# A change to a kernel

A Trainium2 kernel in raw Bass. Each change is traced through the code before it is run; then its result is given, and at the end why.

## The inputs

From the reference program:

~~~python
kernel_name = 'mk_conv_seq_d2_conv_nhwc64_3f072b'
~~~

The reference program's inputs, by name, type and shape:

~~~text
x: float32 [2, 256, 64, 64]
L0_conv_w_theta: float32 [128, 256]
L0_conv_b_theta: float32 [128]
L0_conv_w_phi: float32 [128, 256]
L0_conv_b_phi: float32 [128]
L0_conv_w_g: float32 [128, 256]
L0_conv_b_g: float32 [128]
L0_conv_w_out: float32 [256, 128]
L0_conv_b_out: float32 [256]
L1_conv_norm1_g: float32 [256]
L1_conv_norm1_b: float32 [256]
L1_conv_qkv_w: float32 [768, 256]
L1_conv_qkv_b: float32 [768]
L1_conv_rpb_table: float32 [225, 8]
L1_conv_proj_w: float32 [256, 256]
L1_conv_proj_b: float32 [256]
L1_conv_gaze_w: float32 [9, 9, 1, 256]
L1_conv_gaze_b: float32 [256]
L1_conv_norm2_g: float32 [256]
L1_conv_norm2_b: float32 [256]
L1_conv_fc1_w: float32 [1024, 256]
L1_conv_fc1_b: float32 [1024]
L1_conv_fc2_w: float32 [256, 1024]
L1_conv_fc2_b: float32 [256]
~~~

## The kernel

This version passes the check below. Parts that the changes do not touch are left out, as marked.

~~~python
from contextlib import ExitStack
import concourse.bass as bass
from concourse import mybir
F32 = mybir.dt.float32
BF16 = mybir.dt.bfloat16
ALU = mybir.AluOpType
ACT = mybir.ActivationFunctionType
X = mybir.AxisListType.X
P = 128
B, C, H, W = 2, 256, 64, 64
PIX = H * W
CH = C // 2
KT = C // P
LK = CH * H
HALF = W
CHUNK = 512
ROWS = CHUNK // W
CHUNKS = PIX // CHUNK
GROUP = 512
QT = GROUP // P
GROUPS = LK // GROUP
UNITS = LK // (2 * P)
MAXCH = QT * LK // 512
KCH = LK // 512
TURNS = UNITS // 4 - 1
VX = 2 * W + 1
# ... lines 27 to 33 left out
PADW = W + GK - 1
# ... lines 35 to 40 left out
VEC = {}
_n = 0
for _name, _w in (("b_g", 1), ("b_out", KT), ("norm1_g", KT), ("norm1_b", KT), ("qkv_b", 3 * KT), ("proj_b", KT),
                  ("gaze_b", KT), ("norm2_g", KT), ("norm2_b", KT), ("fc1_b", FT), ("fc2_b", KT)):
    VEC[_name] = _n
    _n += _w
NVEC = _n
def nonlocal_part(nc, x, wqk, bqk, wg, wout, vec, ident, x1):
    with ExitStack() as ctx:
# ... lines 50 to 56 left out
        wout_sb = sb("wout_sb", [P, C])
        vec_sb = sb("vec_sb1", [P, NVEC])
        ident_sb = sb("ident_sb1", [P, P])
        x_ring = sb("x_ring", [P, 2, KT, ROWS, 2, W])
        proj = sb("proj", [P, 2, 2, 2 * CH])
        q1 = sb("q1", [P, LK], BF16)
        q2 = sb("q2", [P, LK], BF16)
# ... lines 64 to 66 left out
        probs = sb("probs", [P, 2, 2 * GROUP])
        p_high = sb("p_high", [P, 4, 2 * GROUP], BF16)
        p_low = sb("p_low", [P, 4, 2 * GROUP], BF16)
        chunk_max = sb("chunk_max", [P, KCH, QT])
        qmax = sb("qmax", [P, QT])
        neg_max = sb("neg_max", [P, QT])
        rden = sb("rden", [P, QT])
        o_high = sb("o_high", [P, QT * W])
        o_low = sb("o_low", [P, QT * W])
        o_grp = sb("o_grp", [P, QT * W])
        x_res = sb("x_res", [P, KT, QT * W])
        y = sb("y", [P, KT, QT * W])
        sT = ctx.enter_context(nc.psum_tensor("sT", [P, 2, 2, 512], F32))
        s_max = ctx.enter_context(nc.psum_tensor("s_max", [P, 2, 512], F32))
        acc = ctx.enter_context(nc.psum_tensor("acc", [P, 2, 512], F32))
        shift_ps, out_ps = s_max[:, 0], s_max[:, 1]
        weights_landed = sem("weights_landed")
        x_landed = [sem("x_landed0"), sem("x_landed1")]
        qk_projected = sem("qk_projected")
        qk_biased = sem("qk_biased")
        high_done = sem("high_done")
        split_done = sem("split_done")
        g_projected = sem("g_projected")
        g_high = sem("g_high")
        g_ready = sem("g_ready")
        kl_zeroed = sem("kl_zeroed")
        max_scored = sem("max_scored")
        max_free = sem("max_free")
        qmax_done = sem("qmax_done")
        neg_ready = sem("neg_ready")
        row_done = sem("row_done")
        row_high = sem("row_high")
        shift_ready = sem("shift_ready")
        scored = sem("scored")
        probs_ready = sem("probs_ready")
        high_ready = sem("high_ready")
        low_ready = sem("low_ready")
        low_ready2 = sem("low_ready2")
        pv_done = sem("pv_done")
        rden_done = sem("rden_done")
        normed = sem("normed")
        out_projected = sem("out_projected")
        res_landed = sem("res_landed")
        y_ready = sem("y_ready")
        y_stored = sem("y_stored")
        LOADS = 6
        block = ctx.enter_context(nc.Block())
        @block.sync
        def _(sp):
            for dst, src in ((wqk_sb[:], wqk.rearrange("(k p) o -> p k o", p=P)), (bqk_sb[:], bqk),
# ... lines 117 to 130 stand in the diff
                        :, :, bass.ts(g, QT * W)]).then_inc(res_landed, 16)
                    sp.wait_ge(y_ready, b * GROUPS + g + 2)
                    sp.dma_start(x1[b].rearrange("(k p) n -> p k n", p=P)[:, :, bass.ts(g, QT * W)],
                                 y[:]).then_inc(y_stored, 16)
            sp.wait_ge(y_stored, 16 * (B * GROUPS + 1))
        @block.tensor
        def _(pe):
            def score_max(n, t, kc, buf):
                pe.wait_ge(max_free, n + 1)
                nc.tensor.matmul(s_max[:, buf], q1[:, bass.ts(t, P)], kh[:, bass.ts(kc, 512)], start=True,
                                 stop=True).then_inc(max_scored, 1)
            def score_t(unit, g, u, buf, free):
                if free:
                    pe.wait_ge(high_ready, unit - 1)
                qs = bass.ts(g, GROUP)
                for k in range(2):
                    ks = bass.ts(2 * u + k, P)
                    nc.tensor.matmul(sT[:, buf, k], kh[:, ks], q1[:, qs], start=True, stop=False)
                    last = nc.tensor.matmul(sT[:, buf, k], kl[:, ks], q2[:, qs], start=False, stop=True)
                last.then_inc(scored, 1)
            def weigh(unit, u, buf, first=False):
                for k, low in enumerate((low_ready, low_ready2)):
                    pe.wait_ge(low, unit + 1)
                    for t in range(QT):
                        out = acc[:, t // 2, (t % 2) * VX:(t % 2 + 1) * VX]
                        cols = slice(k * GROUP + t * P, k * GROUP + (t + 1) * P)
                        nc.tensor.matmul(out, p_high[:, buf, cols], g_sb[:, 2 * u + k, :],
                                         start=first and k == 0 and t % 2 == 0, stop=False, skip_group_check=True)
                        last = nc.tensor.matmul(out[:, 0:W + 1], p_low[:, buf, cols], g_sb[:, 2 * u + k, 0:W + 1],
                                                start=False, stop=False, skip_group_check=True)
                last.then_inc(pv_done, 1)
            def shift_rows(grp):
                pe.wait_ge(neg_ready, grp + 2)
                for t in range(QT):
# ... lines 165 to 187 stand in the diff
                        score_t(u0 + u + 1, g, u + 1, (j + 1) % 2, True)
                        if ahead:
                            for c in (2 * j, 2 * j + 1):
                                score_max(n0 + 8 * i + 8 + c, (g + 1) * QT + c % QT, 2 * i + 2 + c // QT, c % 2)
                        weigh(u0 + u - 1, u - 1, (j + 1) % 4)
                score_t(u0 + UNITS - 1, g, UNITS - 1, 1, True)
                weigh(u0 + UNITS - 3, UNITS - 3, 1)
                if ahead:
# ... lines 196 to 206 stand in the diff
                    for k in range(2):
                        chunk = b * CHUNKS + 2 * i + k
                        pe.wait_ge(x_landed[k], 64 * (b * (CHUNKS // 2) + i) + 64)
                        for hh in range(ROWS // 2):
                            if hh >= 2:
                                pe.wait_ge(qk_biased, chunk * 4 + hh)
                            else:
                                pe.wait_ge(qk_biased, chunk * 4 + 1)
                            for j in range(2):
                                row = 2 * hh + j
                                for kt in range(KT):
                                    xs = x_ring[:, k, kt, row].rearrange("p c w -> p (c w)")
                                    last = nc.tensor.matmul(sT[:, hh % 2, 0, j * 2 * CH:(j + 1) * 2 * CH], xs,
                                                            wqk_sb[:, kt], start=kt == 0, stop=kt == KT - 1)
                            last.then_inc(qk_projected, 1)
                        pe.wait_ge(g_ready, chunk + 1)
                        for kt in range(KT):
                            last = nc.tensor.matmul(s_max[:, 0], wg_sb[:, kt], x_ring[:, k, kt, :, 0], start=kt == 0,
                                                    stop=kt == KT - 1)
                        last.then_inc(g_projected, 1)
                with pe.Fori(0, MAXCH // 8) as i:
                    pe.wait_ge(split_done, (b + 1) * CHUNKS * 4 + 1)
                    pe.wait_ge(g_ready, (b + 1) * CHUNKS + 1)
                    pe.wait_ge(y_ready, b * GROUPS + 1)
# ... lines 231 to 239 stand in the diff
            def exponent(unit, buf, reused, reused_high):
                act.wait_ge(scored, unit + 1)
                if reused:
                    act.wait_ge(low_ready, unit - 1)
                    act.wait_ge(low_ready2, unit - 1)
                src = sT[:, buf % 2].rearrange("p k n -> p (k n)")
                nc.scalar.activation(probs[:, buf % 2], src, ACT.Exp).then_inc(probs_ready, 1)
                if reused_high:
                    act.wait_ge(pv_done, unit - 3)
                nc.scalar.activation(p_high[:, buf], src, ACT.Exp).then_inc(high_ready, 1)
            with act.Fori(0, B) as b:
                with act.Fori(0, CHUNKS) as c:
                    chunk = b * CHUNKS + c
                    for hh in range(ROWS // 2):
                        act.wait_ge(qk_biased, chunk * 4 + hh + 2)
                        pr = proj[:, hh % 2]
                        cols = bass.ds(c * ROWS * CH + hh * 2 * CH, 2 * CH)
                        def two(t, lo=0, hi=P):
                            return t[lo:hi, cols].rearrange("p (r o) -> p r o", r=2)
# ... lines 259 to 265 stand in the diff
                    u0 = (b * GROUPS + g) * UNITS
                    for u in range(4):
                        exponent(u0 + u, u, u >= 2, False)
                    with act.Fori(0, TURNS) as i:
                        for k in range(4):
                            exponent(u0 + 4 * i + 4 + k, k, True, True)
        @block.gpsimd
# ... lines 273 to 278 stand in the diff
                    pool.wait_ge(high_ready, 4 * i + buf + 1)
                    nc.gpsimd.tensor_tensor(p_low[:, buf, GROUP:], probs[:, buf % 2, GROUP:], p_high[:, buf, GROUP:],
                                            ALU.subtract).then_inc(low_ready2, 1)
        @block.vector
        def _(dve):
            def maximum(n0, c, buf):
                dve.wait_ge(max_scored, n0 + c + 1)
                nc.vector.tensor_reduce(chunk_max_flat[:, bass.ds(c, 1)], s_max[:, buf], X,
                                        ALU.max).then_inc(max_free, 1)
            def low_probs(unit, buf):
                dve.wait_ge(high_ready, unit + 1)
                nc.vector.tensor_tensor(p_low[:, buf, 0:GROUP], probs[:, buf % 2, 0:GROUP], p_high[:, buf, 0:GROUP],
                                        ALU.subtract).then_inc(low_ready, 1)
            def negate(grp):
                dve.wait_ge(max_free, 2 + (grp + 1) * MAXCH)
                dve.wait_ge(neg_ready, grp + 1)
# ... lines 295 to 316 stand in the diff
                    for j in range(4):
                        low_probs(u0 + 4 * i + 1 + j, (j + 1) % 4)
                        for c in (2 * j, 2 * j + 1):
                            look(8 * i + 8 + c, c % 2)
                low_probs(u0 + UNITS - 3, 1)
                if ahead:
# ... lines 323 to 330 stand in the diff
                    return a.rearrange("p (b t w) -> p b t w", b=2, t=2)
                for bank in range(2):
                    last = nc.vector.reciprocal(rden[:, 2 * bank:2 * bank + 2].unsqueeze(2), outs[:, bank, :, W:W + 1])
                last.then_inc(rden_done, 1)
                dve.wait_ge(rden_done, 3 * grp + 1)
                scale = tiles(rden[:]).to_broadcast([P, 2, 2, W])
                nc.vector.tensor_tensor(tiles(o_low[:]), outs[:, :, :, W + 1:VX], scale, ALU.mult).then_inc(rden_done, 1)
# ... lines 338 to 351 stand in the diff
            nc.vector.memset(chunk_max[:, 1], 0.0).then_inc(max_free, 1)
            nc.vector.memset(g_sb[:, :, W:W + 1], 1.0)
            nc.vector.memset(kl[HALF:P, :].bitcast(F32), 0.0).then_inc(kl_zeroed, 1)
            dve.wait_ge(kl_zeroed, 1)
            nc.vector.memset(kl[HALF:HALF + 1, :], 1.0)
            nc.vector.memset(kl[HALF + 32:HALF + 33, :], 1.0)
            with dve.Fori(0, B) as b:
                nc.vector.memset(q2[HALF:P, :].bitcast(F32), 0.0)
                with dve.Fori(0, CHUNKS) as c:
                    chunk = b * CHUNKS + c
                    def bias(hh):
                        dve.wait_ge(split_done, chunk * 4 + (hh if hh >= 2 else 1))
                        dve.wait_ge(qk_projected, chunk * 4 + hh + 1)
                        nc.vector.tensor_tensor(proj[:, hh % 2], sT[:, hh % 2, 0].rearrange("p (r o) -> p r o", r=2),
                                                bqk_sb[:].unsqueeze(1).to_broadcast([P, 2, 2 * CH]),
                                                ALU.add).then_inc(qk_biased, 1)
                    def low(hh):
                        dve.wait_ge(high_done, chunk * 4 + hh + 1)
                        cols = bass.ds(c * ROWS * CH + hh * 2 * CH, 2 * CH)
                        pr = proj[:, hh % 2]
                        ql = q1[HALF:P, cols].rearrange("p (r o) -> p r o", r=2)
                        nc.vector.tensor_tensor(ql, pr[HALF:P, :, 0:CH], ql, ALU.subtract)
                        nc.vector.tensor_tensor(kl[0:HALF, cols].rearrange("p (r o) -> p r o", r=2),
                                                pr[0:HALF, :, CH:2 * CH],
                                                kh[0:HALF, cols].rearrange("p (r o) -> p r o", r=2),
                                                ALU.subtract).then_inc(split_done, 1)
                    bias(0)
                    bias(1)
                    low(0)
                    bias(2)
                    low(1)
                    bias(3)
                    low(2)
                    low(3)
                    dve.wait_ge(g_high, chunk + 1)
                    rows = g_sb[:, bass.ts(c, ROWS)]
                    nc.vector.scalar_tensor_tensor(rows[:, :, W + 1:VX], s_max[:, 0].rearrange("p (r w) -> p r w", w=W),
                                                   vec_sb[:, VEC["b_g"]:VEC["b_g"] + 1], rows[:, :, 0:W],
                                                   ALU.add, ALU.subtract).then_inc(g_ready, 1)
                with dve.Fori(0, MAXCH // 2) as i:
# ... lines 392 to 401 stand in the diff
            return ctx.enter_context(nc.sbuf_tensor("window_" + name, shape, dt))
        def sem(name):
            return ctx.enter_context(nc.semaphore("window_" + name))
        PAIRS = CHUNK // P
        qkvw_sb = sb("qkvw_sb", [P, KT, 3 * C])
        bv_sb = sb("bv_sb", [P, C])
        rpb_sb = sb("rpb_sb", [P, HP * WS * WS])
        vec_sb = sb("vec_sb2", [P, NVEC])
        ident_sb = sb("ident_sb2", [P, P])
        mean_w = sb("mean_w", [P, P])
        eps = sb("eps", [P, 1])
        x_in = sb("x_in", [P, 2, KT, CHUNK])
        xc = sb("xc", [P, KT, CHUNK])
        sq = sb("sq", [P, KT, CHUNK])
        std = sb("std", [P, CHUNK])
        rstd = sb("rstd", [P, CHUNK])
        xh = sb("xh", [P, KT, CHUNK])
        xn = sb("xn", [P, KT, CHUNK])
        qm = sb("qm", [P, KT, 2, W // WS, 2, WS * WS])
        qb4 = sb("qb4", [P, KT])
        k_sb = sb("k_sb", [P, KT, CHUNK])
        vt = sb("vt", [P, 2, 4, C])
        att = sb("att", [P, PAIRS, CHUNK])
        amax = sb("amax", [P, PAIRS, NH])
        den = sb("den", [P, PAIRS, NH])
        rden = sb("rden2", [P, PAIRS, NH])
        attT = sb("attT", [P, 2, CHUNK])
        o_sb = sb("o_sb", [P, 2, KT, CHUNK])
        def bank(name):
            return ctx.enter_context(nc.psum_tensor("window_" + name, [P, 512], F32))
        pj = [bank("pj0"), bank("pj1")]
        sc = [bank("sc0"), bank("sc1")]
        tp = [bank("tp0"), bank("tp1")]
        ob = [bank("ob0"), bank("ob1")]
        weights_landed = sem("weights_landed2")
        setup_done = sem("setup_done")
        x_landed = [sem("xin_landed0"), sem("xin_landed1")]
        mean_done = sem("mean_done")
        centered = sem("centered")
# ... lines 441 to 467 left out
        TILES = B * CHUNKS
        def v(name, kt=0):
            return vec_sb[:, VEC[name] + kt:VEC[name] + kt + 1]
        def win(t):
            return t.rearrange("p (c r s) -> p r c s", c=W // WS, r=WS)
# ... lines 473 to 478 left out
        def _(sp):
            for dst, src in ((vec_sb[:], vec), (qkvw_sb[:], qkvw.rearrange("(k p) o -> p k o", p=P)), (bv_sb[:], bv),
                             (rpb_sb[:], rpb), (ident_sb[:], ident)):
                sp.dma_start(dst, src).then_inc(weights_landed, 16)
            def load(b, i, k):
                sp.dma_start(x_in[:, k], x1[b].rearrange("(k p) n -> p k n", p=P)[
                    :, :, bass.ts(i, CHUNK)]).then_inc(x_landed[k], 16)
            def pair(b, i, following):
                for k in range(2):
                    n = b * CHUNKS + 2 * i + k
                    if following:
                        sp.wait_ge(centered, n + 2)
                        load(following[0], 2 * following[1] + k, k)
                    sp.wait_ge(vt_ready, n * 2 + 4)
                    rows = v_img[b].rearrange("q (r i) (s c) n -> i c r s q n", i=WS, c=WS)[bass.ds(2 * i + k, 1)]
                    for c in range(W // WS):
                        half = slice(64 * (c % 2), 64 * (c % 2) + 64)
                        for q in range(4):
                            sp.dma_start(rows[0, c, :, :, q], vt[half, k, c // 2, 64 * q:64 * q + 64]).then_inc(
                                v_stored[k], 16)
            load(0, 0, 0)
            load(0, 1, 1)
            for b in range(B):
                with sp.Fori(0, CHUNKS // 2 - 1) as i:
                    pair(b, i, (b, i + 1))
                pair(b, CHUNKS // 2 - 1, (b + 1, 0) if b + 1 < B else None)
            for k in range(2):
                sp.wait_ge(v_stored[k], 16 * 32 * (TILES // 2) + 1)
                sp.wait_ge(o_stored[k], 16 * (TILES // 2) + 1)
        @block.gpsimd
        def _(pool):
            for s, free in ((centered, 1), (scaled, 1), (xn_ready, 1), (vt_ready, 2), (o_copied, 1), (att_biased, 2),
                            (transposed, PAIRS), (attT_ready, 2), (attended, 2), (v_stored[0], 1), (v_stored[1], 1),
                            (o_stored[0], 1), (o_stored[1], 1)):
                pool.sem_inc(s, free)
            with pool.Fori(0, TILES) as n:
# ... lines 515 to 530 left out
        def _(pe):
            def mean(j, k):
                pe.wait_ge(x_landed[k], 16 * (j + 1))
# ... lines 534 to 541 left out
            def qkv(n):
# ... lines 543 to 548 left out
                for ct in range(KT):
                    project(pj[ct], ct * P)
                for ct in range(KT):
                    project(tp[ct], C + ct * P)
# ... lines 553 to 575 left out
            def weigh(n, k, p):
                pe.wait_ge(attT_ready, n * PAIRS + p + 3)
                if p == 0:
                    pe.wait_ge(o_copied, n + 1)
                pe.sem_inc(weighing, 1)
                for w in range(2):
                    for h in range(NH):
                        r = h % 4
                        col = (p * KT + h // 4) * 64
                        last = nc.tensor.matmul(ob[w][32 * r:32 * r + 32, col:col + 64],
                                                vt[64 * w:64 * w + 64, k, p, v_col(h):v_col(h) + HD],
                                                attT[64 * w:64 * w + 64, p % 2, h * 64:(h + 1) * 64],
                                                start=True, stop=True)
                last.then_inc(attended, 1)
            def chunk(n, k, following):
                for ct in range(KT):
                    pe.wait_ge(q_ready[ct], n + 1)
                    pe.wait_ge(k_ready[ct], n + 1)
# ... lines 594 to 604 left out
                weigh(n, k, 0)
                turn(n, 2)
                weigh(n, k, 1)
                turn(n, 3)
                weigh(n, k, 2)
                weigh(n, k, 3)
# ... lines 611 to 617 left out
            with pe.Fori(0, TILES // 2 - 1) as j:
                chunk(2 * j, 0, j)
                chunk(2 * j + 1, 1, j + 1)
            chunk(TILES - 2, 0, TILES // 2 - 1)
            chunk(TILES - 1, 1, None)
        @block.scalar
        def _(act):
# ... lines 625 to 652 left out
            def outputs(n, j, k):
# ... lines 654 to 662 left out
                act.dma_start(o_att.rearrange("b i (k p) n -> (b i) p k n", p=P)[bass.ds(n, 1)].squeeze(0),
                              o_sb[:, k]).then_inc(o_stored[k], 16)
            def chunk(n, j, k, following):
# ... lines 666 to 688 left out
            with act.Fori(0, TILES // 2 - 1) as j:
                for k in range(2):
                    chunk(2 * j + k, j, k, True)
            chunk(TILES - 2, TILES // 2 - 1, 0, True)
            chunk(TILES - 1, TILES // 2 - 1, 1, False)
        @block.vector
        def _(dve):
# ... lines 696 to 709 left out
            def queries_keys_values(n, j, k):
                dve.wait_ge(projected, n * SLOTS + 2)
                for r in range(4):
                    rows = slice(32 * r, 32 * r + 32)
                    last = nc.vector.tensor_scalar(qm_head(rows, 1, r), pj[1][rows, :].rearrange(
                        "p (c t) -> p c t", c=WS), SCALE, qb4[rows, 1:2], ALU.mult, ALU.add)
                last.then_inc(q_ready[1], 1)
                dve.wait_ge(projected, n * SLOTS + 4)
                nc.vector.tensor_scalar(k_sb[:, 1], tp[1][:], v("qkv_b", 3), None, ALU.add).then_inc(k_ready[1], 1)
                dve.wait_ge(v_stored[k], 16 * 32 * j + 1)
                for h in range(2):
                    dve.wait_ge(projected, n * SLOTS + 5 + h)
                    nc.vector.tensor_tensor(vt[:, k, 2 * h:2 * h + 2], pj[h][:].rearrange("p (q c) -> p q c", q=2),
                                            bv_sb[:].unsqueeze(1).to_broadcast([P, 2, C]),
                                            ALU.add).then_inc(vt_ready, 1)
            def by_window(a):
                return a.rearrange("p (h w m) -> p h w m", h=HP, w=2)
            def bias_and_max(n, p):
                dve.wait_ge(att_scored, n * PAIRS + p + 1)
                dve.wait_ge(transposed, n * PAIRS + p + 1)
                nc.vector.tensor_tensor(by_window(att[:, p]), by_window(sc[p % 2][:]),
                                        rpb_sb[:].rearrange("p (h m) -> p h m", h=HP).unsqueeze(2)
                                        .to_broadcast([P, HP, 2, WS * WS]), ALU.add).then_inc(att_biased, 1)
# ... lines 733 to 735 left out
            def denominators(n, p):
                dve.wait_ge(exped, n * PAIRS + p + 1)
                nc.vector.tensor_reduce(den[:, p], att[:, p].rearrange("p (g m) -> p g m", g=NH),
                                        X, ALU.add).then_inc(den_done, 1)
                dve.wait_ge(den_done, n * PAIRS + p + 1)
                nc.vector.reciprocal(rden[:, p], den[:, p]).then_inc(rden_done, 1)
            def chunk(n, k, following):
# ... lines 743 to 759 left out
            nc.vector.tensor_scalar(qb4[:], vec_sb[:, VEC["qkv_b"]:VEC["qkv_b"] + KT], SCALE, None,
# ... lines 761 to 765 left out
            with dve.Fori(0, TILES // 2 - 1) as j:
                chunk(2 * j, 0, j)
                chunk(2 * j + 1, 1, j + 1)
            chunk(TILES - 2, 0, TILES // 2 - 1)
            chunk(TILES - 1, 1, None)
def conv_part(nc, v_img, taps, gz):
    with ExitStack() as ctx:
# ... lines 773 to 776 left out
        v_sb = sb("v_sb", [P, 2, B, PADW, 2 * QC])
        band = sb("band", [P, BANDS, KT, 4, GE, H])
        v_ch = sb("v_ch", [P, 2, KT, 4, B, PADW])
        conv = [ctx.enter_context(nc.psum_tensor(f"conv{k}", [P, 4, B * W], F32)) for k in range(2)]
# ... lines 781 to 791 left out
        def _(sp):
            with sp.Fori(0, GROUPS8 // BANDS) as t:
                for s in range(BANDS):
                    sp.wait_ge(convolved, t * BANDS + s + 1)
                    for kt in range(KT):
                        for half in range(2):
                            line = taps[bass.ds(kt * P + (t * BANDS + s) * 4, 1), half, 0:1]
                            src = bass.AP(tensor=line.tensor, offset=line.offset,
                                          ap=[[1, H], [2 * LINE, 4 * GE], [1, H]])
                            sp.dma_start(band[64 * half:64 * half + 64, s, kt].rearrange("p c e h -> p (c e) h"),
                                         src).then_inc(band_landed[s], 16)
        @block.gpsimd
        def _(pool):
            for s, n in ((convolved, BANDS), (gz_copied, 2)):
                pool.sem_inc(s, n)
# ... lines 807 to 809 left out
        def _(act):
            def load(q):
                for b in range(B):
                    for half in range(2):
                        at = GK // 2 - half
                        act.dma_start(v_sb[64 * half:64 * half + 64, q % 2, b, at:at + W],
                                      v_img[b, q]).then_inc(v_landed[q % 2], 16)
            act.wait_ge(padding_done, 2)
            load(0)
            load(1)
            for q in range(4):
                act.wait_ge(v_landed[q % 2], 64 * (q // 2 + 1))
                with act.Fori(0, PERQ // 2) as j:
                    for s in range(2):
                        act.wait_ge(convolved, q * PERQ + 2 * j + s + BANDS - 1)
                        for kt in range(KT):
                            src = v_sb[:, q % 2, :, :, kt * QC:(kt + 1) * QC].rearrange("p b w c -> p c (b w)")
                            last = nc.scalar.activation(v_ch[:, s, kt].rearrange("p c b w -> p c (b w)"),
                                                        src[:, bass.ds(8 * j + 4 * s, 4)], ACT.Identity)
                        last.then_inc(v_split, 1)
                if q + 2 < 4:
                    act.wait_ge(v_split, (q + 1) * PERQ)
                    load(q + 2)
        @block.tensor
        def _(pe):
            with pe.Fori(0, GROUPS8 // BANDS) as t:
                for s in range(BANDS):
# ... lines 837 to 840 left out
                    pe.sem_inc(convolving, 1)
                    for c in range(4):
                        for kt in range(KT):
                            for e in range(GE):
                                last = nc.tensor.matmul(conv[s % 2][64 * kt:64 * kt + 64, c],
                                                        band[:, s, kt, c, e], v_ch[:, s % 2, kt, c, :, 2 * e:2 * e + W],
# ... lines 847 to 849 left out
        def _(dve):
            with dve.Fori(0, GROUPS8 // 2) as j:
                for s in range(2):
                    dve.wait_ge(convolved, 2 * j + s + 1 + BANDS)
                    nc.vector.tensor_copy(gz[:, bass.ds(8 * j + 4 * s, 4)], conv[s][:]).then_inc(gz_copied, 1)
def turn_part(nc, gz, o_att, flip, osum):
    with ExitStack() as ctx:
# ... lines 857 to 862 left out
        N = B * W // 4
        block = ctx.enter_context(nc.Block())
        @block.sync
        def _(sp):
            sp.dma_start(flip_sb[:], flip).then_inc(flip_landed, 16)
            for b in range(B):
                for kt in range(KT):
                    sp.dma_start(osum[:, kt, b * PIX:(b + 1) * PIX].rearrange("p (i n) -> p i n", i=CHUNKS),
# ... lines 871 to 882 left out
        def _(dve):
            dve.wait_ge(o_landed, 16 * B * KT)
            for n in range(N):
                b, w = divmod(4 * n, W)
                dve.wait_ge(turned_done, n + 1)
                for kt in range(KT):
                    o = osum[:, kt, b * PIX:(b + 1) * PIX].rearrange("p (i r w) -> p w r i", i=WS, r=WS)[:, w:w + 4]
                    last = nc.vector.tensor_tensor(o, turned[n % 4][:, :, kt].rearrange("p w (r i) -> p w r i", i=WS),
                                                   o, ALU.add)
                last.then_inc(added, 1)
def mlp_part(nc, x1, osum, projw, fc1w, fc2w, vec, out):
    with ExitStack() as ctx:
# ... lines 895 to 901 left out
        vec_sb = sb("vec_sb2", [P, NVEC])
        mean_w = sb("mean_w", [P, P])
        eps = sb("eps", [P, 1])
        x_in = sb("x_in", [P, 2, KT, CHUNK])
        xc = sb("xc", [P, KT, CHUNK])
        sq = sb("sq", [P, KT, CHUNK])
        std = sb("std", [P, CHUNK])
        rstd = sb("rstd", [P, CHUNK])
        xh = sb("xh", [P, KT, CHUNK])
        xn = sb("xn", [P, 2, KT, CHUNK])
        x2 = sb("x2", [P, 2, KT, CHUNK])
        hid = sb("hid", [P, FT, CHUNK])
        y = sb("y2", [P, KT, CHUNK])
# ... lines 915 to 922 left out
        x_landed = [sem("xin_landed0"), sem("xin_landed1")]
# ... lines 924 to 931 left out
        out_projected = sem("out_projected2")
# ... lines 933 to 936 left out
        y_ready = sem("y_ready2")
        y_stored = sem("y_stored2")
        LOADS = 4
        def v(name, kt=0):
            return vec_sb[:, VEC[name] + kt:VEC[name] + kt + 1]
        def o_rows(kt, n):
            return osum[:, kt].rearrange("p (i r s c) -> p i r c s", i=B * CHUNKS, r=WS, s=WS)[
                :, bass.ds(n, 1)].squeeze(1)
        block = ctx.enter_context(nc.Block())
        @block.sync
        def _(sp):
            for dst, src in ((vec_sb[:], vec), (projw_sb[:], projw.rearrange("(k p) o -> p k o", p=P)),
                             (fc1w_sb[:], fc1w.rearrange("(k p) o -> p k o", p=P)),
                             (fc2w_sb[:], fc2w.rearrange("(k p) o -> p k o", p=P))):
                sp.dma_start(dst, src).then_inc(weights_landed, 16)
            def load(b, i, k):
                sp.dma_start(x_in[:, k], x1[b].rearrange("(k p) n -> p k n", p=P)[
                    :, :, bass.ts(i, CHUNK)]).then_inc(x_landed[k], 16)
            def pair(b, i, following):
                for k in range(2):
                    n = b * CHUNKS + 2 * i + k
                    if following:
                        nb, ni = following
                        sp.wait_ge(x2_ready, n + 2)
                        load(nb, 2 * ni + k, k)
                    sp.wait_ge(y_ready, n + 2)
                    sp.dma_start(out[b].rearrange("(k p) n -> p k n", p=P)[:, :, bass.ts(2 * i + k, CHUNK)],
                                 y[:]).then_inc(y_stored, 16)
            load(0, 0, 0)
            load(0, 1, 1)
            for b in range(B):
                with sp.Fori(0, CHUNKS // 2 - 1) as i:
                    pair(b, i, (b, i + 1))
                pair(b, CHUNKS // 2 - 1, (b + 1, 0) if b + 1 < B else None)
            sp.wait_ge(y_stored, 16 * (B * CHUNKS + 1))
        @block.gpsimd
        def _(pool):
            for s in (centered, scaled, xn_ready, x2_ready, y_ready, fc2_done):
                pool.sem_inc(s, 1)
            pool.sem_inc(y_stored, 16)
        @block.tensor
        def _(pe):
            def project(n):
                for ct in range(KT):
                    for kt in range(KT):
                        last = nc.tensor.matmul(pj[ct][:], projw_sb[:, kt, ct * P:(ct + 1) * P],
                                                o_rows(kt, n), start=kt == 0, stop=kt == KT - 1)
                last.then_inc(out_projected, 1)
# ... lines 985 to 995 left out
            def chunk(n, k, following):
# ... lines 997 to 1003 left out
                def fc2(ft):
                    if ft == 0:
                        pe.wait_ge(y_ready, n + 1)
                    pe.wait_ge(hid_ready, n * FT + ft + 3)
                    for ct in range(KT):
                        last = nc.tensor.matmul(ob[ct][:], fc2w_sb[:, ft, ct * P:(ct + 1) * P], hid[:, ft],
# ... lines 1010 to 1031 left out
            with pe.Fori(0, B * CHUNKS // 2 - 1) as j:
                for k in range(2):
                    chunk(2 * j + k, k, True)
            chunk(B * CHUNKS - 2, 0, True)
            chunk(B * CHUNKS - 1, 1, False)
        @block.scalar
        def _(act):
            act.sem_inc(hid_ready, 2)
# ... lines 1040 to 1053 left out
            def chunk(n, k, following):
# ... lines 1055 to 1070 left out
            with act.Fori(0, B * CHUNKS // 2 - 1) as j:
                for k in range(2):
                    chunk(2 * j + k, k, True)
            chunk(B * CHUNKS - 2, 0, True)
            chunk(B * CHUNKS - 1, 1, False)
        @block.vector
        def _(dve):
# ... lines 1078 to 1080 left out
            def norm(n, j, k):
                dve.wait_ge(out_projected, n + 1)
                dve.wait_ge(x_landed[k], 16 * (j + 1))
                for ct in range(KT):
                    last = nc.vector.scalar_tensor_tensor(x2[:, k, ct], pj[ct][:], v("proj_b", ct), x_in[:, k, ct],
                                                          ALU.add, ALU.add)
# ... lines 1087 to 1099 left out
            def chunk(n, k, following):
                if following is not None:
                    dve.wait_ge(y_ready, n + 1)
                    norm(n + 1, following, 1 - k)
                dve.wait_ge(fc2_done, n + 2)
                dve.wait_ge(y_stored, 16 * n + 16)
                for ct in range(KT):
                    last = nc.vector.scalar_tensor_tensor(y[:, ct], ob[ct][:], v("fc2_b", ct), x2[:, k, ct],
                                                          ALU.add, ALU.add)
                last.then_inc(y_ready, 1)
            norm(0, 0, 0)
            with dve.Fori(0, B * CHUNKS // 2 - 1) as j:
                chunk(2 * j, 0, j)
                chunk(2 * j + 1, 1, j + 1)
            chunk(B * CHUNKS - 2, 0, B * CHUNKS // 2 - 1)
            chunk(B * CHUNKS - 1, 1, None)
def program(nc, x, wqk, bqk, wg, wout, vec, ident, qkvw, bv, rpb, projw, taps, flip, fc1w, fc2w, out):
    x1 = nc.dram_tensor("x1_scratch", (B, C, PIX), F32).ap()
    nonlocal_part(nc, x, wqk, bqk, wg, wout, vec, ident, x1)
    v_img = nc.dram_tensor("v_scratch", (B, 4, H, W, 2 * QC), F32).ap()
    o_att = nc.dram_tensor("o_scratch", (B, CHUNKS, C, CHUNK), F32).ap()
    window_part(nc, x1, qkvw, bv, rpb, vec, ident, v_img, o_att)
    with ExitStack() as ctx:
        gz = ctx.enter_context(nc.sbuf_tensor("gz", [P, P, B * W], F32))
        conv_part(nc, v_img, taps, gz)
        osum = ctx.enter_context(nc.sbuf_tensor("osum", [P, KT, B * PIX], F32))
        turn_part(nc, gz, o_att, flip, osum)
        mlp_part(nc, x1, osum, projw, fc1w, fc2w, vec, out)
def kernel(**inputs):
# ... lines 1129 to 1133 left out
    def cols(v):
        return v.reshape(-1, P).T
    vec = np.concatenate([cols(v) for v in (
        a[L0 + "b_g"], a[L0 + "b_out"], a[L1 + "norm1_g"], a[L1 + "norm1_b"], a[L1 + "qkv_b"], a[L1 + "proj_b"],
# ... lines 1138 to 1146 left out
    arrays = {
        "x": a["x"].reshape(B, C, PIX),
# ... lines 1149 to 1169 left out
    args.append(nc.dram_tensor("out_x", (B, C, PIX), F32, kind="ExternalOutput").ap())
    program(nc, *args)
    r = run_bass_kernel_spmd(nc, [fed], core_ids=[0])
    return r.results[0]["out_x"].reshape(B, C, H, W)
~~~

## The check

Each version is built for the chip and then run in the instruction-level simulator with its race detector on. The run must end, and the outputs must be finite and agree with the reference within bounds. A version can fail by a data race, a semaphore race, a deadlock, NaN or inf, wrong values, a read of memory that it has not written, or a refusal by the build. The simulator fills memory that was never written with NaN and refuses most reads of bytes that still belong to an earlier tile. The race detector takes semaphore waits and drains, with what follows from them, as order. Queue order serves between TensorE's matmuls and transposes, except in the row-tile case below; on another engine it does not order a compute instruction's write after an earlier compute instruction's read, whatever the distance. It also counts as data races, when nothing orders them, two engines on one PSUM bank and 32-partition quadrant, reads included; two matmuls from different row tiles of one tiling mode into one bank and quadrant; and two Pool instructions in which different Q7 cores both read or both write the same 16 partitions, the cores being counted from each operand's start partition. A wait on an engine's compute instruction covers its earlier compute instructions. Most reads of SBUF or PSUM bytes last written under another tensor's name are refused, padding included.

## Change 1, to the kernel above

~~~diff
--- before.py
+++ after.py
@@ -117,14 +117,19 @@
                              (wg_sb[:], wg.rearrange("(k p) o -> p k o", p=P)), (wout_sb[:], wout),
                              (vec_sb[:], vec), (ident_sb[:], ident)):
                 sp.dma_start(dst, src).then_inc(weights_landed, 16)
-            with sp.Fori(0, B) as b:
-                with sp.Fori(0, CHUNKS // 2) as i:
-                    for k in range(2):
-                        sp.wait_ge(g_projected, b * CHUNKS + 2 * i + 1)
-                        for kt in range(KT):
-                            for copy in range(2):
-                                sp.dma_start(x_ring[:, k, kt, :, copy], x[b, kt * P:(kt + 1) * P, bass.ts(
-                                    2 * i + k, CHUNK)].rearrange("p (r w) -> p r w", w=W)).then_inc(x_landed[k], 16)
+            def load(b, i):
+                for k in range(2):
+                    sp.wait_ge(g_projected, b * CHUNKS + 2 * i + k + 1)
+                    for kt in range(KT):
+                        for copy in range(2):
+                            sp.dma_start(x_ring[:, k, kt, :, copy], x[b, kt * P:(kt + 1) * P, bass.ts(
+                                2 * i + k, CHUNK)].rearrange("p (r w) -> p r w", w=W)).then_inc(x_landed[k], 16)
+            load(0, 0)
+            for b in range(B):
+                with sp.Fori(1, CHUNKS // 2) as i:
+                    load(b, i)
+                if b + 1 < B:
+                    load(b + 1, 0)
                 with sp.Fori(0, GROUPS) as g:
                     sp.wait_ge(y_ready, b * GROUPS + g + 1)
                     sp.dma_start(x_res[:], x[b].rearrange("(k p) n -> p k n", p=P)[
@@ -165,23 +170,31 @@
                     last = nc.tensor.matmul(shift_ps[:, t * P:(t + 1) * P], neg_max[:, t:t + 1].to_broadcast([P, P]),
                                             ident_sb[:], start=True, stop=True)
                 last.then_inc(row_done, 1)
-            def group(grp, g, ahead):
+            def start(grp, g):
+                pe.wait_ge(shift_ready, grp + 1)
+                score_t(grp * UNITS, g, 0, 0, False)
+                score_t(grp * UNITS + 1, g, 1, 1, False)
+            def project_out(grp):
+                pe.wait_ge(normed, grp + 2)
+                for ct in range(KT):
+                    last = nc.tensor.matmul(out_ps[:, ct * QT * W:(ct + 1) * QT * W], wout_sb[:, ct * P:(ct + 1) * P],
+                                            o_grp[:], start=True, stop=True)
+                last.then_inc(out_projected, 1)
+            def group(grp, g, first, ahead):
                 n0 = (grp + 1) * MAXCH
                 def look(c):
                     if ahead:
                         score_max(n0 + c, (g + 1) * QT + c % QT, c // QT, c % 2)
-                pe.wait_ge(shift_ready, grp + 1)
                 u0 = grp * UNITS
-                score_t(u0, g, 0, 0, False)
-                score_t(u0 + 1, g, 1, 1, False)
+                if not first:
+                    project_out(grp - 1)
+                score_t(u0 + 2, g, 2, 0, True)
                 pe.wait_ge(y_ready, grp + 1)
                 for c in range(4):
                     look(c)
-                score_t(u0 + 2, g, 2, 0, True)
+                weigh(u0, 0, 0, first=True)
                 for c in range(4, 8):
                     look(c)
-                pe.wait_ge(normed, grp + 1)
-                weigh(u0, 0, 0, first=True)
                 with pe.Fori(0, TURNS) as i:
                     for j in range(4):
                         u = 4 * i + 2 + j
@@ -196,11 +209,8 @@
                     shift_rows(grp + 1)
                 weigh(u0 + UNITS - 2, UNITS - 2, 2)
                 weigh(u0 + UNITS - 1, UNITS - 1, 3)
-                pe.wait_ge(normed, grp + 2)
-                for ct in range(KT):
-                    last = nc.tensor.matmul(out_ps[:, ct * QT * W:(ct + 1) * QT * W], wout_sb[:, ct * P:(ct + 1) * P],
-                                            o_grp[:], start=True, stop=True)
-                last.then_inc(out_projected, 1)
+                if ahead:
+                    start(grp + 1, g + 1)
             pe.wait_ge(weights_landed, 16 * LOADS)
             with pe.Fori(0, B) as b:
                 with pe.Fori(0, CHUNKS // 2) as i:
@@ -231,9 +241,12 @@
                     for c in range(8):
                         score_max(b * GROUPS * MAXCH + 8 * i + c, c % QT, 2 * i + c // QT, c % 2)
                 shift_rows(b * GROUPS)
-                with pe.Fori(0, GROUPS - 1) as g:
-                    group(b * GROUPS + g, g, True)
-                group(b * GROUPS + GROUPS - 1, GROUPS - 1, False)
+                start(b * GROUPS, 0)
+                group(b * GROUPS, 0, True, True)
+                with pe.Fori(1, GROUPS - 1) as g:
+                    group(b * GROUPS + g, g, False, True)
+                group(b * GROUPS + GROUPS - 1, GROUPS - 1, False, False)
+                project_out(b * GROUPS + GROUPS - 1)
         @block.scalar
         def _(act):
             act.wait_ge(weights_landed, 16 * LOADS)
@@ -259,7 +272,7 @@
                         nc.scalar.copy(two(q1), pr[:, :, 0:CH])
                         nc.scalar.copy(two(kh), pr[:, :, CH:2 * CH])
                         nc.scalar.copy(two(q2, 0, HALF), pr[0:HALF, :, 0:CH]).then_inc(high_done, 1)
-                    act.wait_ge(g_projected, chunk + 2)
+                    act.wait_ge(g_projected, chunk + 3)
                     nc.scalar.activation(g_sb[:, bass.ts(c, ROWS), 0:W], s_max[:, 0].rearrange("p (r w) -> p r w", w=W),
                                          ACT.Identity, bias=vec_sb[:, VEC["b_g"]:VEC["b_g"] + 1]).then_inc(g_high, 1)
                 with act.Fori(0, GROUPS) as g:
@@ -273,6 +286,7 @@
         def _(pool):
             for s in (qk_biased, split_done, g_ready, g_projected, normed, neg_ready, y_ready):
                 pool.sem_inc(s, 1)
+            pool.sem_inc(g_projected, 1)
             pool.sem_inc(y_stored, 16)
             with pool.Fori(0, B * GROUPS * UNITS // 4) as i:
                 for buf in range(4):
@@ -295,22 +309,34 @@
                 nc.vector.tensor_reduce(qmax[:], chunk_max[:].rearrange("p k t -> p t k"), X, ALU.max).then_inc(qmax_done, 1)
                 dve.wait_ge(qmax_done, grp + 1)
                 nc.vector.tensor_scalar(neg_max[:], qmax[:], -1.0, None, ALU.mult).then_inc(neg_ready, 1)
-            def write_shift(grp, g):
+            def write_shift_high(grp, g):
+                dve.wait_ge(row_done, grp + 1)
+                nc.vector.tensor_copy(q2[HALF:P, bass.ts(g, GROUP)], shift_ps[HALF:P, :]).then_inc(row_high, 1)
+            def write_shift_low(grp, g):
                 cols = bass.ts(g, GROUP)
-                dve.wait_ge(row_done, grp + 1)
-                nc.vector.tensor_copy(q2[HALF:P, cols], shift_ps[HALF:P, :]).then_inc(row_high, 1)
                 dve.wait_ge(row_high, grp + 1)
                 nc.vector.tensor_tensor(q2[HALF + 32:P, cols], shift_ps[HALF + 32:P, :], q2[HALF + 32:P, cols],
                                         ALU.subtract).then_inc(shift_ready, 1)
-            def group(grp, g, ahead):
+            def residual(grp):
+                dve.wait_ge(out_projected, grp + 1)
+                dve.wait_ge(res_landed, 16 * (grp + 1))
+                dve.wait_ge(y_stored, 16 * grp + 16)
+                for ct in range(KT):
+                    last = nc.vector.scalar_tensor_tensor(
+                        y[:, ct], out_ps[:, ct * QT * W:(ct + 1) * QT * W],
+                        vec_sb[:, VEC["b_out"] + ct:VEC["b_out"] + ct + 1], x_res[:, ct], ALU.add, ALU.add)
+                last.then_inc(y_ready, 1)
+            def group(grp, g, first, ahead):
                 n0 = (grp + 1) * MAXCH
                 u0 = grp * UNITS
                 def look(c, buf):
                     if ahead:
                         maximum(n0, c, buf)
+                if not first:
+                    residual(grp - 1)
+                low_probs(u0, 0)
                 for c in range(4):
                     look(c, c % 2)
-                low_probs(u0, 0)
                 for c in range(4, 8):
                     look(c, c % 2)
                 with dve.Fori(0, TURNS) as i:
@@ -323,8 +349,10 @@
                     negate(grp + 1)
                 low_probs(u0 + UNITS - 2, 2)
                 if ahead:
-                    write_shift(grp + 1, g + 1)
+                    write_shift_high(grp + 1, g + 1)
                 low_probs(u0 + UNITS - 1, 3)
+                if ahead:
+                    write_shift_low(grp + 1, g + 1)
                 dve.wait_ge(pv_done, (grp + 1) * UNITS)
                 outs = acc[:, :, 0:2 * VX].rearrange("p b (t w) -> p b t w", t=2)
                 def tiles(a):
@@ -338,14 +366,6 @@
                 nc.vector.tensor_tensor(tiles(o_high[:]), outs[:, :, :, 0:W], scale, ALU.mult).then_inc(rden_done, 1)
                 dve.wait_ge(rden_done, 3 * grp + 3)
                 nc.vector.tensor_tensor(o_grp[:], o_high[:], o_low[:], ALU.add).then_inc(normed, 1)
-                dve.wait_ge(out_projected, grp + 1)
-                dve.wait_ge(res_landed, 16 * (grp + 1))
-                dve.wait_ge(y_stored, 16 * grp + 16)
-                for ct in range(KT):
-                    last = nc.vector.scalar_tensor_tensor(
-                        y[:, ct], out_ps[:, ct * QT * W:(ct + 1) * QT * W],
-                        vec_sb[:, VEC["b_out"] + ct:VEC["b_out"] + ct + 1], x_res[:, ct], ALU.add, ALU.add)
-                last.then_inc(y_ready, 1)
             chunk_max_flat = chunk_max[:].rearrange("p k t -> p (k t)")
             dve.wait_ge(weights_landed, 16 * LOADS)
             nc.vector.memset(chunk_max[:, 0], 0.0).then_inc(max_free, 1)
@@ -392,10 +412,13 @@
                     for k in range(2):
                         maximum(b * GROUPS * MAXCH, 2 * i + k, k)
                 negate(b * GROUPS)
-                write_shift(b * GROUPS, 0)
-                with dve.Fori(0, GROUPS - 1) as g:
-                    group(b * GROUPS + g, g, True)
-                group(b * GROUPS + GROUPS - 1, GROUPS - 1, False)
+                write_shift_high(b * GROUPS, 0)
+                write_shift_low(b * GROUPS, 0)
+                group(b * GROUPS, 0, True, True)
+                with dve.Fori(1, GROUPS - 1) as g:
+                    group(b * GROUPS + g, g, False, True)
+                group(b * GROUPS + GROUPS - 1, GROUPS - 1, False, False)
+                residual(b * GROUPS + GROUPS - 1)
 def window_part(nc, x1, qkvw, bv, rpb, vec, ident, v_img, o_att):
     with ExitStack() as ctx:
         def sb(name, shape, dt=F32):
~~~

### Trace

1. Hunks in order.
- SP: `load(b, i)` waits `g_projected >= b*CHUNKS + 2*i + k + 1` per slot. The first load of batch b+1 moves ahead of batch b's store loop. Touches `x_ring`, `x_landed`.
- PE: `start` and `project_out` are split out. The projection of group grp-1 runs inside group grp. `wait_ge(normed, grp + 1)` before the first `weigh` goes. Touches `sT`, `acc`, `s_max` bank 1 (`out_ps`).
- PE tail and batch body: `start(grp+1)` ends each group that has `ahead`, and `project_out` closes the batch.
- ACT: `g_projected` wait becomes `chunk + 3`.
- Pool: one more `sem_inc(g_projected, 1)`, placed after the list loop.
- DVE: `write_shift` is split, `residual` is deferred, and `low_probs(u0, 0)` moves before the looks.

2. Sizes: LK=8192, UNITS=32, TURNS=7, MAXCH=64, CHUNKS=8, GROUPS=16.

3. Ring reuse. With both Pool increments in, `g_projected` is n+2 after n chunks. The load for (i=1, k=0) waits for 3, so chunk 0 is done, and that is the slot's last user. For (1,1) it waits for 4, so chunk 1 is done. For (3,1) it waits for 8, so chunk 5 is done. Batch 1's first loads wait for 9 and 10, chunks 6 and 7. The printed `x_ring` readers are PE matmuls no later than the incrementing one. Data order holds. `x_landed[k] >= 64*(...)+64` also stays a full count, since the next four DMAs for a slot wait for the chunk that consumed the previous four.

4. ACT at chunk 0 waits for 3, which is two Pool increments plus PE's chunk 0. Could PE's chunk 1 stand in for a Pool increment? PE waits `g_ready >= 2` for it, which DVE raises only after `g_high`, which ACT raises after this wait. It cannot, so this wait has one meaning.

5. The start-up waits on SP. `load(0, 0)` waits for 1 at k=0 and for 2 at k=1. Pool's order is `qk_biased, split_done, g_ready, g_projected, normed, neg_ready, y_ready`, then `pool.sem_inc(g_projected, 1)`. The value 2 is meant to be Pool's two. Can another increment supply it?
After Pool's first `g_projected`, SP loads slot 0. PE chunk 0 needs `x_landed[0] >= 64`, `qk_biased`, the DVE/ACT hand-offs through `split_done` and `high_done`, then `g_ready >= 1`. Pool raises `g_ready` before even its first `g_projected`. None of these needs `x_landed[1]`, `y_ready`, or anything behind Pool's second increment. PE's `last.then_inc(g_projected, 1)` for chunk 0 therefore has no order with that second increment.

6. SP's k=1 wait for 2 can thus be met by {Pool first, Pool second} or by {Pool first, PE chunk 0}. PE's increment is not held behind this wait, because chunk 0 does not use slot 1. Slot 1 is empty then, so no byte is harmed by either meeting, but the increments meeting the wait come from two unordered engines. The old code had a single Pool increment, and PE could not increment until SP had passed `>= 1`. The new second increment is what opens the choice. This is the pattern of a semaphore race.

7. Removed `normed` wait before `weigh(u0, 0, 0, first=True)`: does DVE still read `acc`? For grp=1, `project_out(0)` waits `normed >= 2`, met by Pool's 1 plus DVE's `o_grp` add, which follows all `acc` reads. At grp=16 the previous batch's closing `project_out(15)` waits for 17. For grp=0 there is no earlier reader. Is Pool's own `normed` increment ordered before DVE's? PE waits `y_ready >= 1` before scoring maxima, and Pool issues `y_ready` after `normed`. That closes it for `normed`, whereas the second `g_projected` comes after `y_ready`.

8. `start(grp+1)` overwrites `sT` buffers 0 and 1 without a `high_ready` wait. PE has just passed `low_ready >= (grp+1)*32` in `weigh(UNITS-1)`. DVE raised it after `high_ready`, so both exponentials reading `sT` are over. ACT rewrites `probs` and `p_high` without extra waits for the first units. Its `scored` wait lands on a matmul after all previous weighs, and those had waited for `low_ready` and `low_ready2`. DVE and Pool writes of `p_low` then follow through `high_ready`.

9. Deadlock at a group boundary? DVE: low 30, shift high, low 31, shift low, normalise, then `residual(grp)`. PE: shift rows, weigh 30, weigh 31, wait `shift_ready`, score units 0 and 1, `project_out`, score unit 2, wait `y_ready`. Neither waits on a later action of the other. PE looks 2 and 3 need DVE maxima, which follow `low_probs(u0, 0)`; its `high_ready` comes from unit 0, already scored. PE's weigh 0 needs that low part, produced earlier. Looks 4–7 match on both sides.

10. `s_max` banks: `shift_ps` is bank 0, `out_ps` bank 1. `project_out(grp-1)` writes bank 1 after the maxima ended, by `neg_ready`. The next looks wait `y_ready >= grp+1`, so `residual(grp-1)` has finished reading. The next batch's g projection uses bank 0, whose shift reads ended at `shift_ready`. At the last batch's end `residual(GROUPS-1)` has a matching `project_out`.

11. `x_res`: SP loads for grp after `y_ready >= grp+1`, so `residual(grp-1)` is done. `residual(grp)` waits `res_landed` 16*(grp+1) and `y_stored` 16*grp+16. `o_low` is rewritten only after DVE passed `out_projected`, behind `normed`. `q2` low shift still waits `row_high`. These hold. No new operand kind or allocation appears.

12. Weighing: the pipelining holds in values, banks and progress. The fault left is the second initial increment of `g_projected`, unordered with PE's chunk 0 increment and both able to satisfy SP's wait for 2. It lies at the very start, independent of later groups. The forecast is a semaphore race. The remaining doubt is whether the detector reports it, since in a usual timing Pool's increment lands long before PE's.

Verdict before the run: it fails with a semaphore race (chance of passing: 30 in 100).

### Result

The version failed with a semaphore race.

~~~text
SemaphoreRace: PE (I-263) increments semaphore 107:g_projected from 2 to 3 and is not ordered after SP (I-64)'s wait for it >= 2, which can be met by Pool (I-1932) (incremented it to 2) and also by this update: on hardware the wait may pass after either.
~~~

## Trying a fix

Steps 5 and 6 found it: I-64 is the k=1 wait for 2, I-1932 Pool's second increment of `g_projected`, I-263 PE's chunk 0 increment. The repair tried here orders PE behind both initial counts; one Pool increment of 2 does so through the k=0 wait.

~~~diff
--- before.py
+++ after.py
@@ -285,7 +285,7 @@
         @block.gpsimd
         def _(pool):
-            for s in (qk_biased, split_done, g_ready, g_projected, normed, neg_ready, y_ready):
+            for s in (qk_biased, split_done, g_ready, normed, neg_ready, y_ready):
                 pool.sem_inc(s, 1)
-            pool.sem_inc(g_projected, 1)
+            pool.sem_inc(g_projected, 2)
             pool.sem_inc(y_stored, 16)
             with pool.Fori(0, B * GROUPS * UNITS // 4) as i:
~~~

The k=0 wait for 1 can now be met only by Pool's step from 0 to 2. PE's chunk 0 follows it through `x_landed[0]`, so its increment comes after the one that the wait for 2 counts. All later totals stay the same. Pool waits for nothing before this increment, so its later place cannot block. A fault in the deferred projection, hidden so far by the early stop, is the remaining risk; the walked bank and buffer handovers make it small. Chance of passing: 88 in 100.

The patched version passed the check.

The pass confirms that joining Pool's two initial counts removes the reported race and that no second fault shows in the simulator; the patched version was not run on a chip. The patch cures the fault: PE's chunk 0 now follows the whole start value through the k=0 wait. No overlap and no other line of the change is given up; the first load only waits for a few more Pool increments.

## Why change 1 failed

For a wait for at least a count, an increment that the wait did not count is safe when it is ordered after the wait, or after the increments that the wait counted. PE's chunk 0 had neither order here. Before the change both slots of the first trip waited for 1, and PE could not increment until SP had passed the k=0 wait.

A chip would likely not be harmed at this wait: slot 1 is empty then, and only chunk 1, which waits for `x_landed[1]`, reads it.

The trace in hindsight. The forecast was right and reached the real cause; steps 5 and 6 decided it. Step 6 also judged correctly that no byte is harmed. Step 5 lists too much for chunk 0: PE waits there for `qk_biased` only up to 3, which Pool's count, `bias(0)` and `bias(1)` make up. Those two need only Pool's count of `split_done` and PE's own `qk_projected`, so no hand-off through `high_done` is needed. The conclusion of step 5 does not depend on it. Step 12's doubt, whether the detector reports it, is settled by the message. Steps 3 and 7 to 11 found the rest sound. The patched version passed with those lines unchanged, which agrees with them for the simulator only. Part of step 3 speaks of "The printed `x_ring` readers", as some lines are left out.

To carry over. When a change raises a semaphore's start value and adds a wait at an intermediate value, check whether a consumer released by the first initial increment can increment before the second. More generally, an increment that such a wait does not count, but by which it can also be met, must be ordered after the wait, or after the increments that the wait counts; one of the two is enough.
